# A change to a kernel

A Trainium2 kernel in raw Bass. Each change is traced through the code before it is run; then its result is given, and at the end why.

## The inputs

From the reference program:

~~~python
kernel_name = 'mk_seq_postln_d2_jaxref_r8_7d7fbb'
~~~

The reference program's inputs, by name, type and shape:

~~~text
L0_attn_x: float32 [4, 512, 256]
L0_attn_q_kernel: float32 [256, 256]
L0_attn_k_kernel: float32 [256, 64]
L0_attn_v_kernel: float32 [256, 64]
L0_attn_out_kernel: float32 [256, 256]
L0_ffn_router_w: float32 [8, 256]
L0_ffn_gate_up_proj: float32 [8, 256, 1024]
L0_ffn_down_proj: float32 [8, 512, 256]
L0_ffn_shared_gate_w: float32 [256, 512]
L0_ffn_shared_up_w: float32 [256, 512]
L0_ffn_shared_down_w: float32 [512, 256]
L1_attn_W_qkv: float32 [768, 256]
L1_attn_b_qkv: float32 [768]
L1_attn_W_out: float32 [256, 256]
L1_attn_b_out: float32 [256]
L1_ffn_w_up_q: int32 [1024, 256]
L1_ffn_w_up_scale: float32 [1024, 4]
L1_ffn_b_up: float32 [1024]
L1_ffn_w_up_lora_a: float32 [256, 16]
L1_ffn_w_up_lora_b: float32 [16, 1024]
L1_ffn_w_down_q: int32 [256, 1024]
L1_ffn_w_down_scale: float32 [256, 16]
L1_ffn_b_down: float32 [256]
L1_ffn_w_down_lora_a: float32 [1024, 16]
L1_ffn_w_down_lora_b: float32 [16, 256]
~~~

## The kernel

This version passes the check below. Parts that the changes do not touch are left out, as marked.

~~~python
from contextlib import ExitStack
import numpy as np
import concourse.bass as bass
from concourse import mybir
F32 = mybir.dt.float32
BF16 = mybir.dt.bfloat16
I32 = mybir.dt.int32
U32 = mybir.dt.uint32
ALU = mybir.AluOpType
ACT = mybir.ActivationFunctionType
AX = mybir.AxisListType
P = 128
B = 4
S = 512
C = 256
NC_ = C // P
NT = S // P
TT = B * NT
NH = 16
HD = C // NH
KV0 = 4
QK0 = C + KV0 * HD
QKV0 = C + 2 * KV0 * HD
E = 8
FE = 512
NF = FE // P
MT = TT + E - 1
HID = 1024
NK = HID // P
RANK = 16
BLOCK = 64
HG = NH // 4
STACK = 6 * HD
UNITS = 3
WIDE = 4
OPENING = ("max", 0)
LN_EPS = 1e-5
RMS_EPS = 1e-6
NEG = -1e30
MAXES = [(qt, h, 4 // (qt + 1) if qt < 2 else 1) for half in range(2) for qt in range(NT)
         for h in range(NH // 2 * half, NH // 2 * (half + 1), 4 // (qt + 1) if qt < 2 else 1)]
A_START = """X0 X1 Q0 Q1 Q2 Q3 rp0 rp1 +X0 +X1 V0 T0 rp2 T1 T2 +Q0 +Q1 +Q2 +Q3 +rp0 +rp1 +rp2"""
A_FIRST = """.rw0 | | | | | +T0 .F0 | >X0 | +T1 | +T2 | .F1 | >X1 | | | .F2 | | |"""
A_SECOND = """-F3 .V0 +Q0 | -P0 | -P1 +Q1 | +Q2 | +Q3 | .F0 +rp0 +rp1 +rp2 | -N0 -N1 | -R0 -Sg0 | -Sg1
-Sg2 -Sg3 | +T0 -Su0 .F1 | +T1 +T2 | -Su1 -Su2 | -Su3 | .F2 | -D0 | -D1 |"""
A_THIRD = """-F3 .V0 +X0 +X1 | +Q0 -P0 | -P1 | +Q1 | +Q2 | .F0 +Q3 +rp0 +rp1 +rp2 | -N0 -N1 | | -Sg0
-Sg1 -R0 -Sg2 -Sg3 | -Su0 .F1 | +T0 | +T1 +T2 -Su1 | -Su2 | -Su3 .F2 | -D0 | -D1 |"""
A_LAST = """.V0 -F3 | | -P0 | -P1 | | .F0 | -N0 | -N1 | -R0 | .F1 | | | | .F2 | | |"""
A_END = """-F3 =Sg0 =Sg1 -P0 -P1 =Sg2 =Sg3 =Su0 -N0 -N1 =Su1 -R0 =Su2 RK0 =Su3 rs0 =D0 -Sg0 =D1 ID0 re0 -Sg1 -Su0 -Su1"""
C_START = """Wb0 Wat0 Wat1 Wat2 *Sg2 *Sg3 *Su2 *Su3 Wq0 Wq1 Wq2 Wo0 cL0 cL1 cE0 *D0 *D1 cX0 cX1 +cL0 +cL1 cQ0 cQ1 cK0 cQ2
cK1 cQ3 cK2 cV0 cK3 cV1 +cE0 Wu0 Wu1 Wu2 Wu3 +cX0 +cX1 +cQ0 +cK0 m m m m +cQ1 +cK1 m m m m m m +cQ2 +cK2 m m m m m m
+cQ3 +cK3 m m m m m m m m m m m m m m m m m m Wd0 m m Wd1 m m Wd2 m m Wd3 m m m m cm0 +cV0 cM0 +cV1"""
C_FIRST = """Wul0 Wdl0 +m +m | Wul1 Wdl1 +m +m +m | Wul2 Wdl2 +m +m +m | Wul3 Wdl3 +m +m +m | .cF0 +m +m | +m +m +m +m | +m +m +m +m
| +m +m +m +m | .cF1 +m +m | +m +m +m +m | +m +m +m +m | +m +m +m +m +m | .cF2 +m +m +m +m | +cm0 +cM0 | >cL0 | >cL1 >cE0 |"""
C_SECOND = """-cF3 +cX0 | -cP0 +cX1 +cQ0 | +cK0 -cP1 +cQ1 | +cK1 +cQ2 | .cF0 +cQ3 +cK2 =cO0 +cK3 | +cV0 +cV1 =cO1
| -cN0 -cN1 -cH0 -cH1 >cL0 | -cH2 -cH3 >cL1 >cE0 +m +m +m +m -cH4 +m +m | .cF1 -cH5 +m +m -cH6 +m +m +m
-cH7 +m | +m +m +m | +m +m +m -cD0 +m +m +m | +m +m -cD1 +m +m +m +m | .cF2 +m +m +m -cD2 +m +m | +m
+m +m +m +m +m +m +m +m +m +m +m | +cm0 +cM0 -cD3 |  |"""
C_THIRD = """-cF3 +cX0 | -cP0 +cX1 +cQ0 | +cK0 -cP1 +cQ1 | +cK1 +cQ2 | .cF0 +cQ3 +cK2 =cO0 +cK3 | +cV0 +cV1 =cO1
| -cN0 -cN1 -cH0 -cH1 | -cH2 -cH3 +m +m +m +m -cH4 +m +m | .cF1 -cH5 +m +m +m -cH6 +m +m +m +m | +m
-cH7 | +m +m +m +m -cD0 +m +m +m | +m +m -cD1 +m +m +m | .cF2 +m +m -cD2 +m +m +m | +m +m +m +m +m
+m +m +m +m +m +m +m +m | +cm0 +cM0 -cD3 |  |"""
C_LAST = """-cF3 | -cP0 | -cP1 | =cO0 | .cF0 =cO1 -cN0 -cN1 | -cH0 -cH1 | -cH2 | -cH3 | .cF1 -cH4 | -cH5 |  |
-cH6 | .cF2 -cH7 | -cD0 | -cD1 | -cO0 |"""
C_END = """-cF3 =cD2 -cP0 -cP1 =cD3 -cN0 -cI0 -cI1 -cI2 -cI3 -cI4 -cN1 -cI5 -cI6 -cI7 =cO1 -cI8 -cI9
-cI10 -cI11 -cD0 -cI12 -cI13 -cD1 -cI14 -cI15 -cO0 -cD2 -cD3 -cO1"""
DVE_ONLY = ("rp", "rs", "re", "V", "F", "cF", "cK", "cL", "cE", "cm", "cO")
def expand(names, b, m):
    steps = []
    for x in names.split():
        sign = x[0] if x[0] in "=-.+>*" else ""
        to = b + {"=": -2, "-": -1, ".": 0, "+": 1, ">": 2, "*": B - 1}[sign] if sign else 0
# ... lines 73 to 81 left out
def attention_order(fills, name):
    steps = []
    last = B * NT * HG - 1
    for b, fill in enumerate(fills):
        m = [0]
        *fill, rest = fill.split("|")
        assert len(fill) == NT * HG and not rest.strip()
        for i, names in enumerate(fill):
            k = b * NT * HG + i
# ... lines 91 to 98 left out
def a_order():
    return (expand(A_START, 0, [0]) + attention_order([A_FIRST, A_SECOND, A_THIRD, A_LAST], "att")
            + expand(A_END, B, [0]))
def c_order():
    return (expand(C_START, 0, [0]) + attention_order([C_FIRST, C_SECOND, C_THIRD, C_LAST], "catt")
            + expand(C_END, B, [0]))
def post_ln_layers(nc, ins, out):
# ... lines 106 to 108 left out
    with ExitStack() as ctx:
        words = (nc.sbuf_bytes_remaining() if callable(nc.sbuf_bytes_remaining) else nc.sbuf_bytes_remaining) // 32 * 8 - 8
        arena = ctx.enter_context(nc.sbuf_tensor("arena", [P, words], F32))
        ps = ctx.enter_context(nc.psum_tensor("ps", [P, 8, 512], F32))
# ... lines 113 to 128 left out
        ident = place([P])
        identb = place([P], BF16)
        upper = place([P])
        ones = place([P])
        negmask = place([P], BF16)
# ... lines 134 to 153 left out
        qkv = place([NT, QKV0])
        rot = place([NT, QK0])
# ... lines 156 to 174 left out
        ss = place([2, NT])
# ... lines 176 to 275 left out
        top[0] = raw_at
        cparts = place([2, 3, S], BF16)
        qf = [place([S])]
        cprobs = place([2, 4, S])
        co_sb = place([HG, S])
        assert top[0] <= raw_end
        top[0] = raw_end
        qf += [place([S])]
        assert top[0] <= small_at, (top[0], small_at)
        top[0] = end_a
        qscr = nc.dram_tensor("q_stacks_dram", [B, 2, 6, P, S], BF16).ap()
        kscr = nc.dram_tensor("k_stack_dram", [B, 6, KV0 * HD, S], BF16).ap()
        cscr = nc.dram_tensor("stacks_dram", [B, 2, 2, 6, P, S], BF16).ap()
        xs_dram = nc.dram_tensor("xs_dram", [TT * P, C], F32).ap()
        yg_dram = nc.dram_tensor("yg_dram", [MT * P, C], F32).ap()
        def sem(name):
            return ctx.enter_context(nc.semaphore(name))
        s_ident = sem("identity_loaded")
        s_const = sem("rope_tables_and_triangle_loaded")
        s_small = sem("small_operands_loaded")
        s_x = [sem(f"x_loaded{b}") for b in range(B)]
        s_w0 = sem("attn_weights_loaded")
        s_w1 = sem("shared_weights_loaded")
        s_gu = sem("gate_up_loaded")
        s_dn = sem("down_loaded")
        s_xs = sem("xs_in_dram")
        hot_ready = sem("one_hots_ready")
        s_ones = sem("ones_ready")
        unit_full = [sem(f"unit_full{i}") for i in range(UNITS)]
        unit_free = [sem(f"unit_free{i}") for i in range(UNITS)]
        rope_done = sem("rope_done")
        v_ready = sem("v_ready")
        part1 = sem("part1_ready")
        parts_ready = sem("parts_ready")
        s_scr = [sem(f"parts_in_dram{i}") for i in range(2)]
        s_stack = [sem(f"stacks_loaded{i}") for i in range(2)]
        s_stack2 = [sem(f"last_q_stacks_loaded{i}") for i in range(2)]
        s_full = [sem(f"scores_full{i}") for i in range(2)]
        exp_done = [sem(f"exp_done{i}") for i in range(2)]
        masked = sem("probs_masked")
        pv_done = sem("pv_done")
        o_evac = sem("o_evacuated")
        at_ready = sem("attention_rows_ready")
        cat_ready = sem("layer1_attention_rows_ready")
        x1_ready = sem("x1_ready")
        silu_done = sem("silu_done")
        topped = sem("top_ready")
        exp_sc = sem("score_exp_ready")
        xs_ready = sem("xs_ready")
        dve = sem("dve_chain")
        poolc = sem("pool_chain")
        slots_ready = sem("slots_ready")
        experts_ready = sem("experts_ready")
        xg_in = [sem(f"xg_loaded{i}") for i in range(2)]
        xgt_ps = sem("xg_transposed")
        xgt_sb = sem("xgT_ready")
        g_full = sem("gate_full")
        u_full = sem("up_full")
        sg_ready = sem("gate_silu_ready")
        h_done = sem("h_ready")
        ht_ps = sem("h_transposed")
# ... lines 337 to 363 left out
        def yrow_of(b):
            return c_a_t.rearrange("p c (h n) -> p (c h) n", n=C) if b == 1 else yrow
        def h_of(b, f):
            if b < B - 1:
                return h_t[:, f, :]
            return h_last[:, f, :] if f < NF // 2 else hid_t[:, f - NF // 2, :]
        def qk_columns(i):
            return slice(C, QK0) if i == 0 else slice(P * (i - 1), P * i)
        def qk_width(i):
            return KV0 * HD if i == 0 else P
        def bank(step):
            return ps[:, 8 - UNITS + unit_no[step] % UNITS, :]
        def take(pe, step):
            if step[:2] == OPENING:
                if step[2] >= WIDE:
                    pe.wait_ge(max_free[step[2] % WIDE], step[2] // WIDE)
                return ps[:, step[2] % WIDE, :]
            u = unit_no[step]
            if u >= UNITS:
                pe.wait_ge(unit_free[u % UNITS], u // UNITS)
            return ps[:, 8 - UNITS + u % UNITS, :]
        def filled(eng, step):
            if step[:2] == OPENING:
                eng.wait_ge(max_full[step[2] % WIDE], step[2] // WIDE + 1)
                return ps[:, step[2] % WIDE, :]
            u = unit_no[step]
            eng.wait_ge(unit_full[u % UNITS], u // UNITS + 1)
            return ps[:, 8 - UNITS + u % UNITS, :]
        def consumed(eng, step):
            if step[:2] == OPENING:
                eng.wait_ge(max_free[step[2] % WIDE], step[2] // WIDE + 1)
                return
            u = unit_no[step]
            eng.wait_ge(unit_free[u % UNITS], u // UNITS + 1)
        def full_of(step):
            if step[:2] == OPENING:
                return max_full[step[2] % WIDE]
            return unit_full[unit_no[step] % UNITS]
        def free_of(step):
            if step[:2] == OPENING:
                return max_free[step[2] % WIDE]
            return unit_free[unit_no[step] % UNITS]
# ... lines 406 to 408 left out
        def _(sp):
            x_rows = ins["x"].rearrange("b (t p) c -> b p t c", p=P)
            sp.dma_start(ident, ins["ident"]).then_inc(s_ident, 16)
            sp.dma_start(x_sb[:, 0:NT, :], x_rows[0]).then_inc(s_x[0], 16)
            sp.dma_start(w_qkv[:, :, 0:C], ins["q_kernel"].rearrange("(c p) n -> p c n", p=P)).then_inc(s_w0, 16)
            sp.dma_start(w_qkv[:, :, C:QK0], ins["k_kernel"].rearrange("(c p) n -> p c n", p=P)).then_inc(s_w0, 16)
            sp.dma_start(w_qkv[:, :, QK0:QKV0], ins["v_kernel"].rearrange("(c p) n -> p c n", p=P)).then_inc(s_w0, 16)
            for dst, name in ((cosb, "cos"), (sinb, "sin"), (upper, "upper")):
                sp.dma_start(dst, ins[name]).then_inc(s_const, 16)
            for dst, src in ((w_o, ins["out_kernel"].rearrange("(c p) n -> p c n", p=P)), (tok_id, ins["tok_id"]),
                             (n_rw[0:E], ins["router_w"]), (iotae, ins["iotae"]), (iotaj, ins["iotaj"]),
# ... lines 420 to 426 left out
            def layer0_parts(b, i):
                w = qk_width(i)
                for j in range(3):
                    if i == 0:
                        dst, src = kscr[b], parts[0:w, 0, 0:3 - j, :]
                    else:
                        dst, src = qscr[b, i - 1], parts[0:w, i % 2, j:j + 1, :].to_broadcast([w, 3 - j, S])
                    sp.dma_start(dst[(0, 3, 5)[j]:(3, 5, 6)[j]].rearrange("r p n -> p r n"), src).then_inc(s_scr[i % 2], 16)
# ... lines 435 to 452 left out
            def gate_up_load(experts):
                for e in experts:
                    sp.dma_start(gu[:, e, :, :], ins["gate_up_proj"][e].rearrange("(c p) n -> p c n", p=P))\
                      .then_inc(s_gu, 16)
            def xs_store(b):
                sp.wait_ge(xs_ready, b + 1)
                sp.dma_start(xs_dram[S * b:S * (b + 1), :].rearrange("(t p) c -> p t c", p=P), xs).then_inc(s_xs, 16)
# ... lines 460 to 492 left out
            def y_store(j, half):
                sp.wait_ge(y_sb, j + 1)
                sp.dma_start(yg_dram[bass.ds(j * P, P), :], yg[:, half, :]).then_inc(y_st[half], 16)
# ... lines 496 to 502 left out
            for dst, src in ((bv_b, ins["b_qkv"][2 * C:3 * C]), (bo_b, ins["b_out"]), (bd_b, ins["b_down"])):
                sp.dma_start(dst, src.rearrange("(a n) -> a n", a=1).to_broadcast([P, C])).then_inc(s_bias, 16)
            sp.dma_start(k_one_rows, ins["bf16_ones"]).then_inc(kones, 16)
            for step in c_steps:
                n, b, i = step
                if n == "cK":
# ... lines 509 to 518 left out
                    if of_k:
                        if b >= 2 and half == 0:
                            sp.wait_ge(pv_done, head0 * B + headc * (b - 1))
                        for t, dst in ((0, cq_stack), (1, ck_stack)):
# ... lines 523 to 535 left out
            sp.wait_ge(s_out, 32 * B)
        @block.tensor
        def _(pe):
            def transposes(step, pieces):
                dst = take(pe, step)
                for col, src, idn, rows in pieces:
                    n = src.shape[0]
                    last = nc.tensor.transpose(dst[0:rows, col:col + n], src, idn)
                last.then_inc(full_of(step), 1)
            def products(step, groups):
                dst = take(pe, step)
                for (rows, lo, hi), pairs in groups:
                    for n, (a, w) in enumerate(pairs):
                        last = nc.tensor.matmul(dst[0:rows, lo:hi], a, w, start=(n == 0), stop=(n == len(pairs) - 1))
                last.then_inc(full_of(step), 1)
            def cols(t):
                return slice(P * t, P * (t + 1))
            def shared_expert(step):
                n, b, i = step
                if n == "D":
                    for f in range(NF):
                        consumed(pe, ("Su", b, f))
                    products(step, [((P, C * t, C * (t + 1)), [(h_of(b, f)[:, cols(2 * i + t)], s_down[:, f, :])
                                                              for f in range(NF)]) for t in range(2)])
                else:
                    pe.wait_ge(s_w1, 48)
                    w = s_gate if n == "Sg" else s_up
                    products(step, [((P, 0, S), [(w[:, c, cols(i)], x1_of[b][:, c, :]) for c in range(2)])])
            def xg_turn(j, half, n, i):
                pe.wait_ge(xg_in[half], 16 * (i + 1))
                if n:
                    pe.wait_ge(xgt_sb, j)
                for c in range(2):
                    last = nc.tensor.transpose(ps[:, 4, cols(c)], xg[:, half, cols(c)], ident)
                last.then_inc(xgt_ps, 1)
            pe.wait_ge(s_ident, 16)
            for step in a_steps:
                n, b, i = step
                if n == "rw":
                    pe.wait_ge(s_small, 96)
                    transposes(step, [(E * c, n_rw[0:E, cols(c)], ident[0:E, 0:E], P) for c in range(2)])
                elif n == "X":
                    pe.wait_ge(s_x[b], 16)
                    transposes(step, [(P * (2 * t + c), x_sb[:, NT * b + 2 * i + t, cols(c)], ident, P)
                                for t in range(2) for c in range(2)])
                elif n == "Q":
                    consumed(pe, ("X", b, 0))
                    consumed(pe, ("X", b, 1))
                    pe.wait_ge(s_w0, 48)
                    products(step, [((P, 0, QKV0), [(x_t[:, c, cols(i)], w_qkv[:, c, :]) for c in range(2)])])
                elif n == "T":
                    pe.wait_ge(rope_done, 3 * b + i + 1)
                    transposes(step, [(P * t, rot[:, t, qk_columns(i)], ident, qk_width(i)) for t in range(NT)])
                elif n == "attS":
                    hg, kt = i // NT, i % NT
                    if i == 0:
                        pe.wait_ge(s_stack[b % 2], 32 * (b // 2 + 1))
                    if hg == HG // 2 and kt == 0:
                        pe.wait_ge(s_stack2[b % 2], 16 * (b // 2 + 1))
                    for g in range(4):
                        if g % 2 == 0 and head0 * b + i:
                            pe.wait_ge(exp_done[g // 2], head0 * b + i)
                        last = nc.tensor.matmul(ps[:, g, :], k_stack[0:STACK, b % 2, hg, cols(kt)],
                                                q_stack[0:STACK, b % 2, 4 * hg + g, :], start=True, stop=True)
                        if g % 2:
                            last.then_inc(s_full[g // 2], 1)
                elif n == "attP":
                    k = head0 * b + i
                    hg, kt = i // NT, i % NT
                    if i == 0:
                        pe.wait_ge(v_ready, b + 1)
                    if kt == 0 and HG * b + hg >= 1:
                        pe.wait_ge(o_evac, HG * b + hg)
                    for g in range(4):
                        if g % 2 == 0:
                            pe.wait_ge(exp_done[g // 2], k + 1)
                        last = nc.tensor.matmul(ps[32 * g:32 * g + 32, 4, :], v_aug[:, kt, hg, :],
                                                (probs0, probs1)[i % 2][:, g, :], start=(kt == 0), stop=(kt == NT - 1))
                    last.then_inc(pv_done, 1)
# ... lines 615 to 618 left out
                elif n == "N":
                    pe.wait_ge(x1_ready, 2 * b + i + 1)
                    transposes(step, [(P * (2 * t + c), x_sb[:, NT * b + 2 * i + t, cols(c)], ident, P)
                                for t in range(2) for c in range(2)])
                elif n == "R":
# ... lines 624 to 631 left out
                elif n == "RK":
                    consumed(pe, ("R", B - 1, 0))
                    pe.wait_ge(topped, 2 * B)
                    pe.wait_ge(s_const, 48)
                    pe.wait_ge(s_ones, 2)
                    flat = onehot.rearrange("p t e -> p (t e)")
                    products(step, [((P, 0, P), [(upper, flat)]), ((P, P, 2 * P), [(ones, flat)])])
# ... lines 639 to 646 left out
            def gate_or_up(j, half, n, up, e):
                if not up:
                    pe.wait_ge(xgt_sb, j + 1)
                    if n >= 2:
                        pe.wait_ge(h_done, j - 1)
                for c in range(2):
                    last = nc.tensor.matmul(ps[:, 2 * half + up, :], xg_t[:, half, c, :],
                                            gu[:, e, c, FE * up:FE * (up + 1)], start=(c == 0), stop=(c == 1))
                last.then_inc(u_full if up else g_full, 1)
            def h_turn(j, half, n):
                pe.wait_ge(h_done, j + 1)
                if n:
                    pe.wait_ge(ht_sb, j)
                for f in range(NF):
                    last = nc.tensor.transpose(ps[:, 5, cols(f)], hh[:, half, cols(f)], ident)
                last.then_inc(ht_ps, 1)
            def down(j, half, n, e):
                pe.wait_ge(ht_sb, j + 1)
                if n >= 2:
                    pe.wait_ge(y_sb, j - 1)
                for f in range(NF):
                    last = nc.tensor.matmul(ps[:, 6 + half, 0:C], hh_t[:, half, f, :], dn[:, e, f, :],
                                            start=(f == 0), stop=(f == NF - 1))
                last.then_inc(y_full, 1)
            def expert(j):
                return pe.value_load(ej_i[0:1, bass.ds(j, 1)], min_val=0, max_val=E - 1)
# ... lines 673 to 679 left out
            def tile_body(j, half, n, i, last=0):
                if last < 2:
                    e1 = expert(j + 1)
                    gate_or_up(j + 1, 1 - half, n + 1, 0, e1)
                h_turn(j, half, n)
                if last < 1:
                    xg_turn(j + 2, half, n + 2, i)
                if last < 2:
                    gate_or_up(j + 1, 1 - half, n + 1, 1, e1)
                down(j, half, n, expert(j))
# ... lines 690 to 699 left out
            for step in c_steps:
# ... lines 701 to 764 left out
                elif n == "cattS":
# ... lines 766 to 771 left out
                    for g in range(4):
                        h = 4 * hg + g
                        if g % 2 == 0:
                            pe.wait_ge(exp_done[g // 2], k)
                        last = nc.tensor.matmul(ps[:, g, P * kt:S], ck_stack[0:STACK + 2, b % 2, h, cols(kt)],
                                                cq_stack[0:STACK + 2, b % 2, h, P * kt:S], start=True, stop=True)
                        if g % 2:
                            last.then_inc(s_full[g // 2], 1)
                elif n == "cattP":
# ... lines 781 to 787 left out
                    for g in range(4):
                        last = nc.tensor.matmul(ps[32 * g:32 * g + 32, 4, P * kt:S],
                                                cv_aug[:, b % 2, kt, 4 * hg + g, :],
                                                cprobs[:, i % 2, g, P * kt:S], start=(kt == 0), stop=(kt == NT - 1))
                    last.then_inc(pv_done, 1)
                elif n == "cP":
                    pe.wait_ge(cat_ready, 2 * (b + 1))
                    products(step, [((P, C * t, C * (t + 1)),
                                     [(c_a_t[:, c, cols(2 * i + t)], w1_o[:, c, :]) for c in range(2)])
                                    for t in range(2)])
                elif n == "cH":
                    consumed(pe, ("cN", b, 0))
                    consumed(pe, ("cN", b, 1))
                    products(step, [((P, 0, S), [(w_up[:, c, cols(i)], c_x3_t[:, c, :]) for c in range(2)])])
                elif n == "cI":
                    half, k = i // NK, i % NK
                    consumed(pe, ("cN", b, half))
                    tok = slice(C * half, C * half + C)
                    products(step, [((P, 0, C), [(w_up[:, c, cols(k)], c_x3_t[:, c, tok]) for c in range(2)])])
                elif n == "cD":
                    for k in range(NK):
                        consumed(pe, ("cI", b, NK * (i // 2) + k) if ("cI", b, 0) in unit_no else ("cH", b, k))
                    products(step, [((P, 0, C), [(hid_t[:, k, cols(i)], w_dn[:, k, :]) for k in range(NK)])])
        @block.scalar
        def _(act):
            copy = ACT.Copy
            for step in a_steps:
                n, b, i = step
                if n == "Q":
                    if i == 0 and b:
                        act.wait_ge(parts_ready, 3 * b)
                        act.wait_ge(v_ready, b)
                    src = filled(act, step)
                    nc.scalar.activation(rot[:, i, 0:C], src[:, 0:C], ACT.Square, accum_out=ss[:, 0, i:i + 1])
                    nc.scalar.activation(rot[:, i, C:QK0], src[:, C:QK0], ACT.Square, accum_out=ss[:, 1, i:i + 1])
                    nc.scalar.activation(qkv[:, i, :], src[:, 0:QKV0], copy).then_inc(free_of(step), 1)
                elif n == "T":
                    if 3 * b + i >= 2:
                        act.wait_ge(s_scr[i % 2], 96 * b if i == 0 else 48 * b if i == 1 else 96 * b + 48)
                    src = filled(act, step)
                    w = qk_width(i)
                    nc.scalar.activation(parts[0:w, i % 2, 0, :], src[0:w, :], copy).then_inc(part1, 1)
                elif n == "attS":
                    if head0 * b + i >= 2:
                        act.wait_ge(pv_done, head0 * b + i - 1)
                    probs = (probs0, probs1)[i % 2]
                    for p in range(2):
                        act.wait_ge(s_full[p], head0 * b + i + 1)
                        nc.scalar.activation(probs[:, 2 * p:2 * p + 2, :], ps[:, 2 * p:2 * p + 2, :], ACT.Exp)\
                          .then_inc(exp_done[p], 1)
                elif n == "attP" and i % NT == NT - 1:
                    act.wait_ge(pv_done, head0 * b + i + 1)
                    if b and i == NT - 1:
                        act.wait_ge(at_ready, 2 * b)
                    nc.scalar.activation(o_sb[:, i // NT, :], ps[:, 4, :], copy).then_inc(o_evac, 1)
                elif n in ("X", "N"):
                    dst = {"X": x_t, "N": x1_of[b]}[n]
                    src = filled(act, step).rearrange("p (t c n) -> p t c n", t=2, c=2)
                    nc.scalar.activation(dst[:, :, 2 * P * i:2 * P * (i + 1)].rearrange("p c (t n) -> p t c n", t=2),
                                         src, copy).then_inc(free_of(step), 1)
                elif n == "R":
                    act.wait_ge(topped, 2 * b + 1)
                    nc.scalar.activation(score_e, top8[:, :, 0], ACT.Exp, scale=-1.0).then_inc(exp_sc, 1)
                elif n == "Sg":
                    src = filled(act, step)
                    if 0 < b < B - 1 and i == 0:
                        filled(act, ("D", b - 1, 0))
                        filled(act, ("D", b - 1, 1))
                    nc.scalar.activation(h_of(b, i), src, ACT.Silu).then_inc(free_of(step), 1)
            def silu_tile(j, half, n):
                act.wait_ge(g_full, j + 1)
                if n >= 2:
                    act.wait_ge(h_done, j - 1)
                nc.scalar.activation(sg[:, half, :], ps[:, 2 * half, :], ACT.Silu).then_inc(sg_ready, 1)
            def ht_tile(j, half, n):
                act.wait_ge(ht_ps, j + 1)
                if n >= 2:
                    act.wait_ge(y_full, j - 1)
                nc.scalar.activation(hh_t[:, half, :, :].rearrange("p f n -> p (f n)"), ps[:, 5, :], copy)\
                  .then_inc(ht_sb, 1)
            act.wait_ge(slots_ready, 1)
# ... lines 869 to 878 left out
            for step in c_steps:
                n, b, i = step
                if n == "Sg":
                    nc.scalar.activation(h_of(b, i), filled(act, step), ACT.Silu).then_inc(free_of(step), 1)
                elif n in ("Wq", "Wo"):
                    dst = w1_qkv[:, :, 2 * P * i:2 * P * (i + 1)] if n == "Wq" else w1_o
                    src = filled(act, step).rearrange("p (r c n) -> p r c n", r=2, c=2)
                    nc.scalar.activation(dst.rearrange("p c (r n) -> p r c n", r=2), src, copy).then_inc(free_of(step), 1)
                elif n == "Wu":
                    c, half = i // 2, i % 2
                    nc.scalar.activation(w_up[:, c, 512 * half:512 * half + 512], filled(act, step), copy)\
                      .then_inc(free_of(step), 1)
                elif n == "Wd":
                    nc.scalar.activation(w_dn[:, 2 * i:2 * i + 2, :].rearrange("p r n -> p (r n)"), filled(act, step), copy)\
                      .then_inc(free_of(step), 1)
                elif n == "cL" and b == 0 and i == 0:
                    act.wait_ge(y_full, MT)
# ... lines 896 to 899 left out
                elif n in ("cX", "cN"):
                    dst = {"cX": c_x_t, "cN": c_x3_t}[n]
                    src = filled(act, step).rearrange("p (t c n) -> p t c n", t=2, c=2)
                    nc.scalar.activation(dst[:, :, 2 * P * i:2 * P * (i + 1)].rearrange("p c (t n) -> p t c n", t=2),
                                         src, copy).then_inc(free_of(step), 1)
                elif n == "cQ":
                    src = filled(act, step)
# ... lines 907 to 912 left out
                    for dst in (qf[i % 2], cparts[:, i % 2, 0, :]):
                        w = 2 * (i % 2) + i // 2
                        last = nc.scalar.activation(dst, src, ACT.Identity, bias=b_qk[:, w:w + 1],
                                                    scale=1.0 if i % 2 else 0.25)
                    last.then_inc(free_of(step), 1)
                elif n == "cattS":
                    kt = i % NT
# ... lines 920 to 925 left out
                elif n == "cM":
                    src = filled(act, step).bitcast(BF16)
                    if b:
                        act.wait_ge(s_m, 32 * b)
                    nc.scalar.activation(m_t[0:2 * NH, :], src[0:2 * NH, 0:S], copy).then_inc(free_of(step), 1)
                elif n == "cI":
                    half, k = i // NK, i % NK
                    nc.scalar.activation(hid_t[:, k, C * half:C * half + C], filled(act, step)[:, 0:C], ACT.Relu,
                                         bias=b_up[:, k:k + 1]).then_inc(free_of(step), 1)
                elif n == "cH":
                    nc.scalar.activation(hid_t[:, i, :], filled(act, step), ACT.Relu, bias=b_up[:, i:i + 1])\
                      .then_inc(free_of(step), 1)
        @block.vector
        def _(v):
            done = [0]
            def link(ins_):
                done[0] += 1
                ins_.then_inc(dve, 1)
                v.wait_ge(dve, done[0])
            def tick(ins_):
                done[0] += 1
                ins_.then_inc(dve, 1)
            def settle():
                v.wait_ge(dve, done[0])
            def rsqrt(x, y, t):
                link(nc.vector.tensor_scalar(y.bitcast(I32), x.bitcast(I32), -0.5, float(0x5F3759DF), ALU.mult, ALU.add))
                for _ in range(3):
                    link(nc.vector.tensor_tensor(t, y, y, ALU.mult))
                    link(nc.vector.scalar_tensor_tensor(out=t, in0=t, scalar=-0.5, in1=x, op0=ALU.mult, op1=ALU.mult))
                    link(nc.vector.scalar_tensor_tensor(out=y, in0=t, scalar=1.5, in1=y, op0=ALU.add, op1=ALU.mult))
            def stats(i, rows):
                for t in range(2):
                    tick(nc.vector.bn_stats(st[:, 2 * i + t, :], rows[:, t, :]))
            def normalise(dst, src, lo, hi, done_sem, n):
# ... lines 960 to 966 left out
                tick(nc.vector.tensor_scalar(xh, mv[:, lo:hi, 1], LN_EPS, -0.5, ALU.add, ALU.mult))
                link(nc.vector.tensor_scalar(x, mv[:, lo:hi, 1], LN_EPS, None, ALU.add))
                link(nc.vector.tensor_scalar(y.bitcast(I32), x.bitcast(I32), -0.5, float(0x5F3759DF), ALU.mult, ALU.add))
                link(nc.vector.tensor_tensor(z, xh, y, ALU.mult))
                for it in range(3):
                    link(nc.vector.tensor_tensor(t, z, y, ALU.mult))
                    tick(nc.vector.scalar_tensor_tensor(out=y, in0=t, scalar=1.5, in1=y, op0=ALU.add, op1=ALU.mult))
                    if it < 2:
                        tick(nc.vector.scalar_tensor_tensor(out=z, in0=t, scalar=1.5, in1=z, op0=ALU.add, op1=ALU.mult))
                    settle()
                for q in range(k):
                    last = nc.vector.tensor_scalar(dst[:, q, :], src[:, q, :], mv[:, lo + q, 0:1], y[:, q:q + 1],
                                                   ALU.subtract, ALU.mult)
                    if q % 2 == 0:
                        tick(last)
                    else:
                        last.then_inc(done_sem, 1)
                settle()
                v.wait_ge(done_sem, n)
            def norm_step(b, i, dst, rows, done_sem, halves):
                stats(i, rows[:, 2 * i:2 * i + 2, :])
                if halves:
                    normalise(dst[:, 2 * i:2 * i + 2, :], rows[:, 2 * i:2 * i + 2, :], 2 * i, 2 * i + 2, done_sem, 2 * b + i + 1)
                elif i:
                    normalise(dst, rows, 0, NT, done_sem, 2 * b + 2)
            def rows_of(hg, turned, rows_t, norm, r, ready, n):
                by_q = turned.rearrange("p (k r) -> p k r", r=2 * HD)
                link(nc.vector.reciprocal(r, by_q[:, :, HD]))
                half = norm.rearrange("p (k r) -> p k r", r=2 * HD)[:, :, HD * (hg % 2):HD * (hg % 2 + 1)]
                link(nc.vector.tensor_tensor(half, by_q[:, :, 0:HD], r.unsqueeze(2).to_broadcast([P, S // (2 * HD), HD]),
                                             ALU.mult))
                if hg % 2:
                    nc.vector.transpose(rows_t[:, hg // 2, :], norm).then_inc(ready, 1)
                    v.wait_ge(ready, n + hg // 2 + 1)
            def shared_expert(step):
                n, b, i = step
                src = filled(v, step)
                if n == "Su":
                    consumed(v, ("Sg", b, i))
                    nc.vector.tensor_tensor(h_of(b, i), src, h_of(b, i), ALU.mult).then_inc(free_of(step), 1)
                else:
                    rows = x_sb[:, NT * b + 2 * i:NT * b + 2 * i + 2, :]
                    v.wait_ge(xs_ready, b + 1)
                    nc.vector.tensor_tensor(rows, src.rearrange("p (t n) -> p t n", t=2), rows, ALU.add)\
                        .then_inc(free_of(step), 1)
            def xgt_tile(j, half, n):
                v.wait_ge(xgt_ps, j + 1)
                if n >= 2:
                    v.wait_ge(u_full, j - 1)
                nc.vector.tensor_copy(xg_t[:, half, :, :].rearrange("p c n -> p (c n)"), ps[:, 4, 0:C]).then_inc(xgt_sb, 1)
            nc.vector.memset(ones, 1.0).then_inc(s_ones, 1)
            nc.vector.memset(v_aug, 1.0).then_inc(s_ones, 1)
            v.wait_ge(s_ones, 2)
            v.wait_ge(s_ident, 16)
            v.wait_ge(s_const, 48)
            tick(nc.vector.tensor_copy(identb, ident))
            link(nc.vector.tensor_scalar(negmask, upper, NEG, None, ALU.mult))
            for step in a_steps:
                n, b, i = step
                if n == "rw":
                    nc.vector.tensor_copy(rw_t, filled(v, step)[:, 0:2 * E].rearrange("p (c e) -> p c e", c=2))\
                      .then_inc(free_of(step), 1)
                elif n == "rp":
                    if i == 0:
                        for t in range(NT):
                            consumed(v, ("Q", b, t))
                        tick(nc.vector.tensor_scalar(rs_a[:, 0:NT], ss[:, 0, :], 1.0 / C, RMS_EPS, ALU.mult, ALU.add))
                        tick(nc.vector.tensor_scalar(rs_a[:, NT:2 * NT], ss[:, 1, :], 1.0 / (KV0 * HD), RMS_EPS, ALU.mult, ALU.add))
                        settle()
                        rsqrt(rs_a, rs_q, rs_b)
                        link(nc.vector.tensor_scalar(rs_q[:, 0:NT], rs_q[:, 0:NT], 0.25, None, ALU.mult))
                    hh2 = HD // 2
                    n_h = qk_width(i) // HD
                    x = qkv[:, :, qk_columns(i)].rearrange("p t (d h) -> p t d h", d=HD)
                    r = rot[:, :, qk_columns(i)].rearrange("p t (d h) -> p t d h", d=HD)
                    tick(nc.vector.tensor_tensor(r[:, :, 0:hh2, :], x[:, :, hh2:HD, :],
                                                 sinb[:, :, 0:hh2].unsqueeze(3).to_broadcast([P, NT, hh2, n_h]), ALU.mult))
                    tick(nc.vector.tensor_tensor(r[:, :, hh2:HD, :], x[:, :, 0:hh2, :],
                                                 sinb[:, :, hh2:HD].unsqueeze(3).to_broadcast([P, NT, hh2, n_h]), ALU.mult))
                    settle()
                    link(nc.vector.tensor_tensor(x, x, cosb.unsqueeze(3).to_broadcast([P, NT, HD, n_h]), ALU.mult))
                    flat = rot[:, :, qk_columns(i)]
                    link(nc.vector.tensor_tensor(flat, flat, qkv[:, :, qk_columns(i)], ALU.add))
                    norm = rs_q[:, NT:2 * NT] if i == 0 else rs_q[:, 0:NT]
                    nc.vector.tensor_tensor(flat, flat, norm.unsqueeze(2).to_broadcast([P, NT, qk_width(i)]),
                                            ALU.mult).then_inc(rope_done, 1)
                    v.wait_ge(rope_done, 3 * b + i + 1)
                elif n == "V":
                    if b:
                        v.wait_ge(pv_done, head0 * b)
                    nc.vector.tensor_copy(v_aug[:, :, :, 0:HD], qkv[:, :, QK0:QKV0].rearrange("p t (h d) -> p t h d", d=HD))\
                      .then_inc(v_ready, 1)
                elif n == "T":
                    w = qk_width(i)
                    src = bank(step)
                    v.wait_ge(part1, 3 * b + i + 1)
                    settle()
                    v.wait_ge(parts_ready, 3 * b + i)
                    pt = parts[0:w, i % 2]
                    nc.vector.tensor_tensor(resid[0:w], src[0:w, :], pt[:, 0, :], ALU.subtract)\
                      .then_inc(free_of(step), 1)
                    consumed(v, step)
                    link(nc.vector.tensor_copy(pt[:, 1, :], resid[0:w]))
# ... lines 1070 to 1076 left out
                elif n == "P":
                    tiles = x_sb[:, NT * b:NT * b + NT, :]
                    rows = tiles[:, 2 * i:2 * i + 2, :]
                    src = filled(v, step).rearrange("p (t n) -> p t n", t=2)
                    nc.vector.tensor_tensor(rows, src, rows, ALU.add).then_inc(free_of(step), 1)
                    consumed(v, step)
                    norm_step(b, i, tiles, tiles, x1_ready, False)
                elif n == "R":
                    src = filled(v, step)[:, 0:NT * E].rearrange("p (t e) -> p t e", e=E)
                    nc.vector.tensor_copy(logits, src).then_inc(free_of(step), 1)
                    consumed(v, step)
                    for t in range(NT):
# ... lines 1089 to 1098 left out
                    nc.vector.tensor_tensor(onehot[:, NT * b:NT * b + NT, :], iotae.unsqueeze(1).to_broadcast([P, NT, E]),
                                            idxf.to_broadcast([P, NT, E]), ALU.is_equal).then_inc(topped, 1)
                    v.wait_ge(exp_sc, b + 1)
                    link(nc.vector.tensor_scalar(score, score_e, 1.0, None, ALU.add))
# ... lines 1103 to 1115 left out
                elif n == "RK":
                    src = filled(v, step)
                    flat = "p t e -> p (t e)"
                    tick(nc.vector.tensor_copy(rank.rearrange(flat), src[:, 0:P]))
                    nc.vector.tensor_copy(cnt_a.rearrange(flat), src[:, P:2 * P]).then_inc(free_of(step), 1)
                    consumed(v, step)
                    settle()
# ... lines 1123 to 1170 left out
                elif n == "ID":
                    src = filled(v, step)
                    link(nc.vector.tensor_scalar(id_hi, src[:, 0:MT], float(P), None, ALU.mult))
                    nc.vector.tensor_tensor(ids, src[:, 24:24 + MT], id_hi, ALU.add).then_inc(free_of(step), 1)
            def h_tile(j, half, n):
                v.wait_ge(sg_ready, j + 1)
                v.wait_ge(u_full, j + 1)
                if n >= 2:
                    v.wait_ge(ht_ps, j - 1)
                nc.vector.tensor_tensor(hh[:, half, :], ps[:, 2 * half + 1, :], sg[:, half, :], ALU.mult).then_inc(h_done, 1)
            def y_tile(j, half, n, i):
                v.wait_ge(y_full, j + 1)
                if n >= 2:
                    v.wait_ge(y_st[half], 16 * i)
                nc.vector.tensor_copy(yg[:, half, :], ps[:, 6 + half, 0:C]).then_inc(y_sb, 1)
            xgt_tile(1, 1, 1)
            h_tile(0, 0, 0)
# ... lines 1188 to 1204 left out
            for step in c_steps:
# ... lines 1206 to 1208 left out
                elif n == "Wat":
                    dst = ua_t if i == 0 else da_t[:, 512 * (i - 1):512 * i]
                    w = C if i == 0 else 512
                    nc.vector.tensor_copy(dst[0:RANK, :], filled(v, step)[0:RANK, 0:w]).then_inc(free_of(step), 1)
                elif n == "Wb":
                    src = filled(v, step)
                    tick(nc.vector.tensor_copy(b_up, src[:, 4:4 + NK]))
                    nc.vector.tensor_copy(b_qk, src[:, 0:4]).then_inc(free_of(step), 1)
                    consumed(v, step)
                    nc.vector.tensor_scalar(b_qk[:, 0:2], b_qk[:, 0:2], 0.25, None, ALU.mult).then_inc(bqk_ready, 1)
                elif n == "Wul":
                    c, half = i // 2, i % 2
                    consumed(v, ("Wu", 0, i))
                    dst = w_up[:, c, 512 * half:512 * half + 512]
                    nc.vector.tensor_tensor(dst, filled(v, step), dst, ALU.add).then_inc(free_of(step), 1)
                elif n == "Wdl":
                    consumed(v, ("Wd", 0, i))
                    dst = w_dn[:, 2 * i:2 * i + 2, :].rearrange("p r n -> p (r n)")
                    nc.vector.tensor_tensor(dst, filled(v, step), dst, ALU.add).then_inc(free_of(step), 1)
                elif n == "cL":
                    tiles = x_sb[:, NT * b:NT * b + NT, :]
# ... lines 1230 to 1248 left out
                elif n == "cV":
# ... lines 1250 to 1254 left out
                    for t in range(2):
                        last = nc.vector.tensor_tensor(cv_aug[:, b % 2, 2 * i + t, :, 0:HD], src[:, t, :, :],
                                                       bv_b.rearrange("p (h d) -> p h d", d=HD), ALU.add)
                        if t == 0:
                            tick(last)
                    last.then_inc(free_of(step), 1)
                    if b == 0:
                        continue
# ... lines 1263 to 1265 left out
                elif n == "max":
# ... lines 1267 to 1270 left out
                    nc.vector.tensor_reduce(mneg[:, qt, h0:h0 + nh],
                                            filled(v, step)[:, 0:nh * w].rearrange("p (h n) -> p h n", n=w),
                                            AX.X, ALU.max, negate=True).then_inc(free_of(step), 1)
                elif n == "cm":
                    for i in range(len(MAXES) - (UNITS if b else WIDE), len(MAXES)):
# ... lines 1276 to 1278 left out
                elif n == "cF":
                    v.wait_ge(pv_done, head0 * B + headc * b + NT * (i + 1))
                    nc.vector.transpose(co_sb[:, i, :], ps[:, 4, :]).then_inc(o_evac, 1)
                    v.wait_ge(o_evac, HG * (B + b) + i + 1)
                    rows_of(i, co_sb[:, i, :], c_a_t, cattn, rden, cat_ready, 2 * b)
                elif n == "cP":
# ... lines 1285 to 1288 left out
                    src = filled(v, step).rearrange("p (t n) -> p t n", t=2)
                    nc.vector.tensor_tensor(rows, src, rows, ALU.add).then_inc(free_of(step), 1)
                    consumed(v, step)
                    norm_step(b, i, tiles, tiles, x3_ready, b == B - 1)
# ... lines 1293 to 1297 left out
                elif n == "cD":
                    row = x_sb[:, NT * b + i, :]
                    nc.vector.tensor_tensor(row, filled(v, step)[:, 0:C], row, ALU.add).then_inc(free_of(step), 1)
                    consumed(v, step)
                elif n == "cO":
# ... lines 1303 to 1306 left out
        def _(pool):
# ... lines 1308 to 1323 left out
            pool.wait_ge(s_nat, 16 * 10)
            nc.gpsimd.tensor_scalar(n_up, n_up.bitcast(I32), 7.5, None, ALU.subtract).then_inc(poolc, 1)
            pool.wait_ge(poolc, 1)
            up4 = n_up.rearrange("p r (k j) -> p (r k) j", j=BLOCK)
            nc.gpsimd.tensor_tensor(up4, up4, n_ups.rearrange("p r k -> p (r k)").unsqueeze(2)
                                    .to_broadcast([P, NK * C // BLOCK, BLOCK]), ALU.mult).then_inc(deq, 1)
            pool.wait_ge(deq, 1)
            nc.gpsimd.tensor_scalar(n_dn, n_dn.bitcast(I32), 7.5, None, ALU.subtract).then_inc(poolc, 1)
            pool.wait_ge(poolc, 2)
            dn4 = n_dn.rearrange("p r (k j) -> p (r k) j", j=BLOCK)
            nc.gpsimd.tensor_tensor(dn4, dn4, n_dns.rearrange("p r k -> p (r k)").unsqueeze(2)
                                    .to_broadcast([P, 2 * HID // BLOCK, BLOCK]), ALU.mult).then_inc(deq, 1)
            pool.wait_ge(deq, 2)
            pool.wait_ge(y_st[0], 16 * (MT // 2 + 1))
            pool.wait_ge(y_st[1], 16 * (MT // 2))
            pool.wait_ge(y_full, MT)
            def gather(b):
                for t in range(NT):
                    nc.gpsimd.indirect_dma_start(out=yrow_of(b)[:, t, :], out_offset=None, in_=yg_dram,
                                                 in_offset=bass.IndirectOffsetOnAxis(ap=slot_i[:, NT * b + t:NT * b + t + 1],
                                                                                     axis=0)).then_inc(gathered[b % 2], 16)
            gather(0)
            gather(1)
            for step in c_steps:
# ... lines 1348 to 1351 left out
                if n == "cV" and b == 0:
                    consumed(pool, ("cX", 0, i))
                    pool.wait_ge(s_bias, 48)
                    rows = x_sb[:, 2 * i:2 * i + 2, :]
                    nc.gpsimd.tensor_tensor(rows, rows, bo_b.unsqueeze(1).to_broadcast([P, 2, C]), ALU.add).then_inc(o_bias, 1)
                if n == "cK" and b == 1:
                    t = i % 2
# ... lines 1359 to 1374 left out
_NAMES = {
# ... lines 1376 to 1384 left out
def shape_constants():
# ... lines 1386 to 1392 left out
    def tiled(a):
        return np.ascontiguousarray(a.reshape(NT, P, HD).transpose(1, 0, 2))
    i = np.arange(P)
    return {
        "bf16_ones": np.full((2, NH * S), 0x3F803F80, np.uint32).view(f),
        "ident": np.eye(P, dtype=f), "upper": (i[:, None] < i[None, :]).astype(f), "cos": tiled(cos), "sin": tiled(sin),
        "iotap": np.tile(np.arange(P, dtype=f), (P, 1)), "iotae": np.tile(np.arange(E, dtype=f), (P, 1)), "tok_id": np.ascontiguousarray(np.arange(TT * P, dtype=f).reshape(TT, P).T), "iotaj": np.tile(np.arange(24, dtype=f), (P, 1)),
    }
def build(nc, arrays):
    args = {n: nc.dram_tensor(f"in_{n}", a.shape, mybir.dt.from_np(a.dtype), kind="ExternalInput").ap()
            for n, a in arrays.items()}
    out = nc.dram_tensor("out_0", (B, S, C), F32, kind="ExternalOutput").ap()
    post_ln_layers(nc, args, out)
# ... lines 1406 to 1427 left out
~~~

## The check

Each version is built for the chip and then run in the instruction-level simulator with its race detector on. The run must end, and the outputs must be finite and agree with the reference within bounds. A version can fail by a data race, a semaphore race, a deadlock, NaN or inf, wrong values, a read of memory that it has not written, or a refusal by the build. The simulator fills memory that was never written with NaN and refuses most reads of bytes that still belong to an earlier tile. The race detector takes semaphore waits and drains, with what follows from them, as order. Queue order serves between TensorE's matmuls and transposes, except in the row-tile case below; on another engine it does not order a compute instruction's write after an earlier compute instruction's read, whatever the distance. It also counts as data races, when nothing orders them, two engines on one PSUM bank and 32-partition quadrant, reads included; two matmuls from different row tiles of one tiling mode into one bank and quadrant; and two Pool instructions in which different Q7 cores both read or both write the same 16 partitions, the cores being counted from each operand's start partition. A wait on an engine's compute instruction covers its earlier compute instructions. Most reads of SBUF or PSUM bytes last written under another tensor's name are refused, padding included.

## Change 1, to the kernel above

~~~diff
--- before.py
+++ after.py
@@ -39,7 +39,7 @@
 NEG = -1e30
 MAXES = [(qt, h, 4 // (qt + 1) if qt < 2 else 1) for half in range(2) for qt in range(NT)
          for h in range(NH // 2 * half, NH // 2 * (half + 1), 4 // (qt + 1) if qt < 2 else 1)]
-A_START = """X0 X1 Q0 Q1 Q2 Q3 rp0 rp1 +X0 +X1 V0 T0 rp2 T1 T2 +Q0 +Q1 +Q2 +Q3 +rp0 +rp1 +rp2"""
+A_START = """X0 X1 Q0 Q1 Q2 Q3 rp0 rp1 +X0 +X1 V0 T0 T1 rp2 +Q0 +Q1 T2 +Q2 +Q3 +rp0 +rp1 +rp2"""
 A_FIRST = """.rw0 | | | | | +T0 .F0 | >X0 | +T1 | +T2 | .F1 | >X1 | | | .F2 | | |"""
 A_SECOND = """-F3 .V0 +Q0 | -P0 | -P1 +Q1 | +Q2 | +Q3 | .F0 +rp0 +rp1 +rp2 | -N0 -N1 | -R0 -Sg0 | -Sg1
 -Sg2 -Sg3 | +T0 -Su0 .F1 | +T1 +T2 | -Su1 -Su2 | -Su3 | .F2 | -D0 | -D1 |"""
@@ -303,6 +303,7 @@
         s_ones = sem("ones_ready")
         unit_full = [sem(f"unit_full{i}") for i in range(UNITS)]
         unit_free = [sem(f"unit_free{i}") for i in range(UNITS)]
+        squared = sem("first_squares_done")
         rope_done = sem("rope_done")
         v_ready = sem("v_ready")
         part1 = sem("part1_ready")
@@ -568,9 +569,22 @@
                 for c in range(2):
                     last = nc.tensor.transpose(ps[:, 4, cols(c)], xg[:, half, cols(c)], ident)
                 last.then_inc(xgt_ps, 1)
+            def keep_clock(n):
+                for _ in range(n):
+                    nc.tensor.matmul(ps[:, 0, :], ones, ones.unsqueeze(1).to_broadcast([P, NT, P]), start=True, stop=True)
+            pe.wait_ge(s_ones, 1)
+            for _ in range(2):
+                for g in range(4):
+                    strip = ones[32 * g:32 * (g + 1), :]
+                    nc.tensor.matmul(ps[:, g, :], strip, strip.unsqueeze(1).to_broadcast([32, NT, P]), start=True, stop=True)
+            keep_clock(2)
             pe.wait_ge(s_ident, 16)
             for step in a_steps:
                 n, b, i = step
+                if step == ("T", 0, 0):
+                    keep_clock(8)
+                elif step == ("attS", 0, 0):
+                    keep_clock(5)
                 if n == "rw":
                     pe.wait_ge(s_small, 96)
                     transposes(step, [(E * c, n_rw[0:E, cols(c)], ident[0:E, 0:E], P) for c in range(2)])
@@ -817,6 +831,12 @@
                     if i == 0 and b:
                         act.wait_ge(parts_ready, 3 * b)
                         act.wait_ge(v_ready, b)
+                    if b == 0:
+                        consumed(act, step)
+                        nc.scalar.activation(rot[:, i, 0:C], qkv[:, i, 0:C], ACT.Square, accum_out=ss[:, 0, i:i + 1])
+                        nc.scalar.activation(rot[:, i, C:QK0], qkv[:, i, C:QK0], ACT.Square, accum_out=ss[:, 1, i:i + 1])\
+                          .then_inc(squared, 1)
+                        continue
                     src = filled(act, step)
                     nc.scalar.activation(rot[:, i, 0:C], src[:, 0:C], ACT.Square, accum_out=ss[:, 0, i:i + 1])
                     nc.scalar.activation(rot[:, i, C:QK0], src[:, C:QK0], ACT.Square, accum_out=ss[:, 1, i:i + 1])
@@ -1018,18 +1038,22 @@
             nc.vector.memset(v_aug, 1.0).then_inc(s_ones, 1)
             v.wait_ge(s_ones, 2)
             v.wait_ge(s_ident, 16)
-            v.wait_ge(s_const, 48)
-            tick(nc.vector.tensor_copy(identb, ident))
-            link(nc.vector.tensor_scalar(negmask, upper, NEG, None, ALU.mult))
             for step in a_steps:
                 n, b, i = step
-                if n == "rw":
+                if n == "Q" and b == 0:
+                    nc.vector.tensor_copy(qkv[:, i, :], filled(v, step)[:, 0:QKV0]).then_inc(free_of(step), 1)
+                elif n == "rw":
+                    tick(nc.vector.tensor_copy(identb, ident))
+                    link(nc.vector.tensor_scalar(negmask, upper, NEG, None, ALU.mult))
                     nc.vector.tensor_copy(rw_t, filled(v, step)[:, 0:2 * E].rearrange("p (c e) -> p c e", c=2))\
                       .then_inc(free_of(step), 1)
                 elif n == "rp":
                     if i == 0:
                         for t in range(NT):
                             consumed(v, ("Q", b, t))
+                        if b == 0:
+                            v.wait_ge(squared, NT)
+                            v.wait_ge(s_const, 48)
                         tick(nc.vector.tensor_scalar(rs_a[:, 0:NT], ss[:, 0, :], 1.0 / C, RMS_EPS, ALU.mult, ALU.add))
                         tick(nc.vector.tensor_scalar(rs_a[:, NT:2 * NT], ss[:, 1, :], 1.0 / (KV0 * HD), RMS_EPS, ALU.mult, ALU.add))
                         settle()
~~~

### Trace

1. The diff, hunk by hunk.
 - `A_START`: `T1` moves before `rp2`, and `T2` moves from before `+Q0` to after `+Q1`. This touches unit numbers and the per-engine order of `rot`, `parts`, `part1` and `parts_ready`.
 - New semaphore `squared`.
 - PE: `keep_clock`, a wait on `s_ones`, 8 strip matmuls into banks 0 to 3, 2 full matmuls into bank 0, then 8 before `("T", 0, 0)` and 5 before `("attS", 0, 0)`.
 - ACT: for `b == 0`, a `Q` step squares out of `qkv` after `consumed(act, step)`, increments `squared`, and continues.
 - DVE: for `b == 0` it copies `Q` PSUM to `qkv`. `identb` and `negmask` move to `rw`. The `s_const` and `squared` waits move to `rp0`.

2. Unit numbers under the new `A_START`. `rp` and `V` are in `DVE_ONLY`, so the others take X0=0, X1=1, Q0..Q3=2..5, +X0=6, +X1=7, T0=8, T1=9, +Q0=10, +Q1=11, T2=12, +Q2=13, +Q3=14 (part of `expand` is left out; this reading takes units in list order). The banks are 5 + u%3. For u=10, `take` waits `unit_free[1]` >= 3, which is unit 7 (+X1) freed by ACT. For u=11 it waits `unit_free[2]` >= 3, which is T0 freed by DVE. For u=12 it waits `unit_free[0]` >= 4, which is T1. On PE alone every wait points at an earlier step.

3. New PE matmuls. Who writes `ones` before PE reads it? `memset(ones, 1.0).then_inc(s_ones, 1)` is the first DVE instruction and the `v_aug` memset the second, so `wait_ge(s_ones, 1)` covers the first. Strip g has partitions 32g to 32g+31 and goes to bank g in both rounds, so two row tiles never share a bank. `keep_clock(2)` then writes bank 0 in full-array mode, while the strip there was row tile 0 of the 32-row mode. That is a different tiling mode, and the TensorE queue orders it. The units use banks 5 to 7, and the first other-engine use of bank 0 is ACT's Exp after `s_full`, signalled by a later matmul. The Trainium skill has matmuls complete in program order. No conflict appears.

4. Legality of those operands. The stationary operand is [128,128] or [32,128] and the moving one is [.,4,128] with step 0, so 512 columns, into a 512-column fp32 output, one bank. The ranks differ (3-D against 2-D) with equal element counts; whether the builder objects is not printed. This stays a small risk of refusal.

5. ACT and DVE at `Q` for b=0. DVE copies unit 2's PSUM into `qkv[:, 0, :]` and increments `unit_free[2]` to 1. ACT waits `unit_free[2]` >= 1, then reads `qkv`. Q3 is unit 5, so the wait is `unit_free[2]` >= 2. Each `squared` increment sits on the second Square, and `v.wait_ge(squared, NT)` asks for 4, which also covers the earlier squares on ACT. DVE's `rp0` overwrites `rot` and reads `ss` only after that. DVE also overwrites `qkv` by `link(... x, x, cosb ...)` after ACT's reads, covered by the same wait. Closed.

6. Moved waits. `sinb` and `cosb` are first read in `rp0`, after `s_const` >= 48. `upper` is read in `rw`, which stands in `A_FIRST`, after `rp0` on DVE, so the same wait covers it. `ident` is covered by `s_ident`. The consumers of `identb` and `negmask` are in lines left out. `topped` and `s_const` waits elsewhere are unaffected.

7. Now the moved `T2` on ACT. ACT walks the same `a_steps`. Its order is X0, X1, Q0..Q3, +X0, +X1, T0, T1, +Q0, +Q1, T2, +Q2, +Q3. Does anything in +Q0 depend on T2? The step is `("Q", 1, 0)`, with b=1, so the new `b == 0` branch is not taken, and these lines run first:
 `if i == 0 and b: act.wait_ge(parts_ready, 3 * b)`, then `act.wait_ge(v_ready, b)`.
 That asks `parts_ready` >= 3 and `v_ready` >= 1. V0 precedes T0 on DVE and needs no wait for b=0, so `v_ready` reaches 1.

8. How high can `parts_ready` be at that point? The increments are in lines 1070 to 1076, left out, but the printed wait at the head of DVE's T step, `v.wait_ge(parts_ready, 3 * b + i)`, fixes the count: T(0,1) wants 1, T(0,2) wants 2, T(1,0) wants 3. That count matches one increment per T step. The wait in ACT, `3 * b`, thus means all three T steps of batch 0, which also protects `rot`, read by T2's transposes and overwritten by +Q0's Square. After T0 and T1 `parts_ready` is 2.

9. What brings the third increment? DVE's T(0,2) runs `v.wait_ge(part1, 3 * b + i + 1)`, so `part1` >= 3, before it computes anything. `part1` is incremented only by ACT's `nc.scalar.activation(parts[0:w, i % 2, 0, :], src[0:w, :], copy).then_inc(part1, 1)`, once per T step. ACT's T2 copy is the third, and it comes after +Q0 in ACT's program. So ACT stands at `parts_ready` >= 3 with the value 2, and DVE stands at `part1` >= 3 with the value 2. Each needs the other.

10. Could another path free it? In the old order T2 preceded +Q0 on ACT, so `part1` reached 3 first and no cycle existed. In the later fills, `A_SECOND` has its +Q0 (batch 2) after `A_FIRST`'s +T2 (batch 1), and `A_THIRD` its +Q0 after `A_SECOND`'s +T2. Only the edited `A_START` reverses the pair. PE can finish +Q0, +Q1 and T2 into banks 6, 7 and 5, since unit 9 is freed by DVE's T1, but +Q2 (unit 13) needs unit 10 freed by ACT and stops too. SP's stores do not increment `parts_ready` in any printed line.

11. Does anything fail earlier? Up to T1 the accesses checked in steps 3, 5 and 6 are ordered, and the build risk in step 4 is minor. The cycle is independent of timing: ACT waits on `parts_ready` while the only producer of the third `part1` is queued behind it. The forecast is a hang between ACT's `("Q", 1, 0)` and DVE's `("T", 0, 2)`, on every schedule, with refusal over the 3-D moving operand a distant second.

Verdict before the run: it deadlocks (chance of passing: 2 in 100).

### Result

The version deadlocked.

~~~text
DeadlockException: Deadlock detected!
simulate(): machine quiescent with 13 timeline(s) still parked — deadlock:
  Core 0: DVE waits for ACT, ACT waits for DVE.
  The program has branches, so an instruction said to be still to come may never run.
  Core 0: DVE is stuck at I-5831 (EventSemaphore, just before kernel.py:1090): part1_ready (Sem123) is 2 and must be >= 3. ACT I-4626 (Activation, kernel.py:849) would add 1, but comes 8 instructions after I-4616, where ACT is stuck; 9 more instructions would add to it.
  Core 0: ACT is stuck at I-4616 (EventSemaphore, just before kernel.py:841): parts_ready (Sem124) is 2 and must be >= 3. DVE I-5836 (TensorTensor, kernel.py:1094) would add 1, but comes 3 instructions after I-5831, where DVE is stuck; 9 more instructions would add to it.
  Core 0: PE is stuck at I-458 (Matmult, kernel.py:550): unit_free1 (Sem118) is 3 and must be >= 4. ACT I-4619 (Activation, kernel.py:843) would add 1, but comes 3 instructions after I-4616, where ACT is stuck; 117 more instructions would add to it.
  Core 0: SP is stuck at I-85 (DMACopy, kernel.py:435): parts_ready (Sem124) is 2 and must be >= 3. DVE I-5836 (TensorTensor, kernel.py:1094) would add 1, but comes 3 instructions after I-5831, where DVE is stuck; 9 more instructions would add to it.
  Core 0: PL is stuck at I-8033 (EventSemaphore, just before kernel.py:1334): last_scores_ready (Sem195) is 0 and must be >= 1. DVE I-6521 (Reciprocal, kernel.py:1128) would add 1, but comes 403 instructions after I-5831, wh
~~~

## Trying a fix

Steps 7 to 9 found it: DVE waits for part1_ready >= 3, ACT for parts_ready >= 3, both at 2. ACT's kernel.py:849 copy must precede its batch 1 "Q". Moving "T2" before "+Q0" supplies that and keeps the wait protecting rot.

~~~diff
--- before.py
+++ after.py
@@ -40,5 +40,5 @@
 MAXES = [(qt, h, 4 // (qt + 1) if qt < 2 else 1) for half in range(2) for qt in range(NT)
          for h in range(NH // 2 * half, NH // 2 * (half + 1), 4 // (qt + 1) if qt < 2 else 1)]
-A_START = """X0 X1 Q0 Q1 Q2 Q3 rp0 rp1 +X0 +X1 V0 T0 T1 rp2 +Q0 +Q1 T2 +Q2 +Q3 +rp0 +rp1 +rp2"""
+A_START = """X0 X1 Q0 Q1 Q2 Q3 rp0 rp1 +X0 +X1 V0 T0 T1 rp2 T2 +Q0 +Q1 +Q2 +Q3 +rp0 +rp1 +rp2"""
 A_FIRST = """.rw0 | | | | | +T0 .F0 | >X0 | +T1 | +T2 | .F1 | >X1 | | | .F2 | | |"""
 A_SECOND = """-F3 .V0 +Q0 | -P0 | -P1 +Q1 | +Q2 | +Q3 | .F0 +rp0 +rp1 +rp2 | -N0 -N1 | -R0 -Sg0 | -Sg1
~~~

ACT now issues the third part1 increment before it waits for three parts_ready increments. Units return to T2=10, +Q0=11 and +Q1=12, as in the passing order, while T1 stays before rp2, whose rot columns are disjoint. The squared semaphore, the early matmuls and the earlier T1 are kept. The remaining risk is a consumer of identb or negmask in left-out lines, or a race that the deadlock hid; it looks small. Chance of passing: 88 in 100.

The patched version passed the check.

The pass confirms that the moved `T2` cures the deadlock and adds no wait. It gives up one part of the change, the overlap of `+Q0` and `+Q1` placed ahead of `T2`; the `T1` before `rp2`, `squared` and the `keep_clock` matmuls remain, though no run tested them one by one. The forecast's doubt about `identb` and `negmask` rested on left-out lines, and the check raised nothing there; the patched version was not run on a chip.

## Why change 1 failed

The deciding rule comes from the code. The wait `3 * b` counts all the T steps of the earlier batches, so each of them must stand ahead of the next batch's Q0 in ACT's order, because ACT itself feeds those steps. The original `A_START` had `T2` before `+Q0`, and that order protected these lines.

A chip would hang too (not run): the in-order instruction streams meet the same unsatisfiable waits, which the Trainium skill on debugging hangs lists as a usual cause.

The trace in hindsight. Steps 7 to 9 decided it and hold. Step 10's PE stop also matches the message: unit 13 needs `unit_free[1]` >= 4.

Step 8 inferred one `parts_ready` increment per T step from printed waits, because the increment lines were left out; the message agrees through I-5836. Step 2 assumed that units follow list order, and the PE figures agree. Step 4 left open whether the builder accepts the 3-D moving operand of the new matmuls. The failing version was already built with them and simulated, and the patched version keeps them and passes. Step 6 left the consumers of `identb` and `negmask` unseen; the pass raises no objection there.

To carry over. When a step list that several in-order engines walk is reordered, recheck each counting wait, such as `parts_ready` >= `3 * b`: where the waiting engine itself feeds a step that the wait counts, its part of that step must stand ahead of the wait in its own order, and no cycle of waits may close through the other engines.
